# A change to a kernel

A Trainium2 kernel in raw Bass. Each change is traced through the code before it is run; then its result is given, and at the end why.

## The inputs

From the reference program:

~~~python
kernel_name = 'mk_adj_preln_d4_adj_r2_f3cd3f'
~~~

The reference program's inputs, by name, type and shape:

~~~text
x: float32 [2048, 512]
adj: float32 [2048, 2048]
L0_gnn_W_seq: float32 [512, 512]
L0_gnn_a1: float32 [32]
L0_gnn_a2: float32 [32]
L0_gnn_W_out: float32 [512, 512]
L0_gnn_b_out: float32 [512]
L1_gnn_W1: float32 [512, 64]
L1_gnn_W2: float32 [64, 64]
L1_gnn_W3: float32 [512, 64]
L1_gnn_U1_0: float32 [512, 512]
L1_gnn_U1_1: float32 [512, 512]
L1_gnn_U2_0: float32 [512, 512]
L1_gnn_U2_1: float32 [512, 512]
L1_gnn_gamma: float32 [512]
L1_gnn_beta: float32 [512]
L2_gnn_W: float32 [8, 512, 64]
L2_gnn_a1: float32 [8, 64]
L2_gnn_a2: float32 [8, 64]
L2_gnn_W1: float32 [256, 512]
L2_gnn_b1: float32 [256]
L2_gnn_W2: float32 [128, 256]
L2_gnn_b2: float32 [128]
L2_gnn_W3: float32 [256, 128]
L2_gnn_b3: float32 [256]
L2_gnn_W4: float32 [512, 256]
L2_gnn_b4: float32 [512]
L3_gnn_W_q: float32 [512, 512]
L3_gnn_b_q: float32 [512]
L3_gnn_W_k: float32 [512, 512]
L3_gnn_b_k: float32 [512]
L3_gnn_W_v: float32 [512, 512]
L3_gnn_b_v: float32 [512]
~~~

## The kernel

This version passes the check below. Parts that the changes do not touch are left out, as marked.

~~~python
from contextlib import ExitStack
import numpy as np
import concourse.bass as bass
from concourse import mybir
F32 = mybir.dt.float32
BF16 = mybir.dt.bfloat16
ALU = mybir.AluOpType
ACT = mybir.ActivationFunctionType
AX = mybir.AxisListType
N = 2048
D = 512
P = 128
NT = N // P
KC = D // P
PARTS = 3
EPS = 1e-5
# ... lines 17 to 26 stand in the diff
        for t in range(first, end):
            for lead, step in steps:
                if 0 <= t + lead < count:
                    step((t + lead) // 2, (t + lead) % 2)
# ... lines 31 to 54 left out
def cols(t, width):
    return bass.ds(t * width, width)
class Program:
# ... lines 58 to 71 left out
    def sb(self, name, shape, dt=F32):
        return self.ctx.enter_context(self.nc.sbuf_tensor(f"{name}_{self.n}", shape, dt))
    def ps(self, name, shape, dt=F32):
        return self.ctx.enter_context(self.nc.psum_tensor(f"{name}_{self.n}", shape, dt))
    def sem(self, name):
        sem = self.nc.alloc_semaphore(f"{name}_{self.n}")
        if not name.rstrip("01").endswith("stored"):
            self.sems.append(sem)
        return sem
    def passed(self, eng):
        eng.sem_inc(self.ticks, 1)
# ... lines 83 to 88 left out
        block = pr.block()
# ... lines 90 to 102 left out
    adjT = c["adjT"]
# ... lines 104 to 107 left out
        loaded = [pr.sem(f"loaded{u}") for u in range(2)]
        cast_done = pr.sem("cast_done")
        turn_done = pr.sem("turn_done")
        kept = pr.sem("kept")
        stored = pr.sem("stored")
        block = pr.block()
# ... lines 114 to 125 left out
        def _(dve):
            dve.sem_inc(cast_done, 2)
            with dve.Fori(0, NT // 2) as i:
                for u in range(2):
                    dve.wait_ge(loaded[u], 16 * i + 16)
                    dve.wait_ge(turn_done, 2 * i + u + 1)
                    nc.vector.tensor_copy(cast[u][:], raw[u][:]).then_inc(cast_done, 1)
# ... lines 133 to 143 left out
        def _(act):
            act.sem_inc(kept, 2)
            with act.Fori(0, NT // 2) as i:
                for u in range(2):
                    act.wait_ge(turn_done, 2 * i + u + 3)
                    nc.scalar.copy(adjT[:, :, cols(2 * i + u, P)], turned[u][:]).then_inc(kept, 1)
def reload_adjacency(pr, c, adjT_dram):
    with pr.stage():
        loaded = pr.sem("loaded")
        block = pr.block()
        @block.sync
        def _(sp):
            sp.dma_start(c["adjT"][:], adjT_dram.rearrange("(t p) n -> p t n", p=P)).then_inc(loaded, 16)
            sp.wait_ge(loaded, 16)
# ... lines 158 to 160 left out
        block = pr.block()
        @block.sync
        def _(sp):
            sp.dma_start(dst, src).then_inc(carried, 16)
            sp.wait_ge(carried, 16)
def norm_and_turn(pr, c, x_dram, h_dram=None):
# ... lines 167 to 176 left out
    turn_done, hT_done = pr.sem("turn_done"), pr.sem("hT_done")
# ... lines 178 to 184 left out
        link = Link(dve, order2, q * 2)
# ... lines 186 to 199 left out
        link = Link(dve, order, t)
# ... lines 201 to 213 left out
            ins = nc.tensor.transpose(turned[:, k, :], h[u][:, k * P:(k + 1) * P], c["id32"][:])
# ... lines 215 to 219 left out
    f.update(x=x, h=h, hT=hT, h_done=h_done, turn_done=turn_done, hT_done=hT_done, std_done=std_done,
             load=load, dve_stats=dve_stats, dve_norm=dve_norm, act_std=act_std, pe_turn=pe_turn, act_hT=act_hT)
# ... lines 222 to 235 left out
        block = pr.block()
        @block.sync
        def _(sp):
            sp.dma_start(wsb[:], w.rearrange("(k p) n -> p k n", p=P)).then_inc(w_loaded, 16)
            for v, a in enumerate((a1, a2)):
                sp.dma_start(arow[:, v, :], a.broadcast_to([P, D])).then_inc(a_loaded, 16)
            f["load"](sp)
        @block.gpsimd
        def _(pool):
            with pool.Fori(0, NT // 2) as i:
                for u in range(2):
                    pool.wait_ge(seq_done, 2 * i + u + 3)
                    pool.dma_start(seq_dram[cols(2 * i + u, P), :], seq[u][:]).then_inc(stored[u], 16)
            for u in range(2):
                pool.wait_ge(stored[u], 16 * (NT // 2))
# ... lines 251 to 273 left out
            pe.sem_inc(f["turn_done"], 2)
# ... lines 275 to 306 left out
        turn_done, rows_done, stored = pr.sem("turn_done"), pr.sem("rows_done"), pr.sem("stored")
        a, b = scores[:, 0], scores[:, 1]
        wide = top_all[:].unsqueeze(1).broadcast_to([P, NT, H])
        block = pr.block()
# ... lines 311 to 323 left out
        def _(pool):
            pool.wait_ge(top_done, 1)
            nc.gpsimd.partition_all_reduce(top_all[:], top[:], P, bass.bass_isa.ReduceOp.max).then_inc(all_done, 1)
        @block.tensor
        def _(pe):
            for t in range(NT):
                ins = nc.tensor.transpose(turned[:, t, :], scores[:, 0, t, :], c["id32"][:])
            ins.then_inc(turn_done, 1)
# ... lines 332 to 341 left out
        def _(sp):
            sp.wait_ge(rows_done, 1)
            sp.dma_start(arow_dram[0:H, :], rows[:]).then_inc(stored, 16)
            sp.wait_ge(stored, 16)
def heads_attend(pr, c, fac, seq_dram, arow_dram, hid_dram, H, DH, g, HG):
    nc = pr.nc
    adjT = c["adjT"]
    W = DH + 1
# ... lines 350 to 353 left out
    with pr.stage():
        R = pr.sb("R", [P, NT, PARTS, HG * 2 * W], BF16)
# ... lines 356 to 359 left out
            loaded, rest_done, hi_done = ([pr.sem(f"{n}{b}") for b in range(4)] for n in ("loaded", "rest_done", "hi_done"))
# ... lines 361 to 415 left out
                            nc.tensor.matmul(total[k][:], c["zero16"][:, 0:P], c["zero16"][:, 0:HG * W],
                                             start=True, stop=False, skip_group_check=True)
# ... lines 418 to 427 left out
                            nc.tensor.matmul(total[k][:], c["zero16"][:, 0:P], c["zero16"][:, 0:HG * W],
                                             start=False, stop=True, skip_group_check=True).then_inc(total_done, 1)
# ... lines 430 to 434 left out
        S = pr.sb("S", [P, NT, 2, W])
        q = pr.sb("q", [P, NT, W])
        den = pr.sb("den", [P, NT, 1])
        acc = [pr.ps(f"acc{k}", [P, per, 2, W]) for k in range(banks)]
# ... lines 439 to 442 left out
        block = pr.block()
# ... lines 444 to 518 left out
                    nc.tensor.matmul(acc[k][:].rearrange("p i v w -> p (i v w)"), c["zero16"][:, 0:P],
                                     c["zero16"][:, 0:per * 2 * W], start=True, stop=False, skip_group_check=True)
# ... lines 521 to 532 left out
                    nc.tensor.matmul(acc[k][:].rearrange("p i v w -> p (i v w)"), c["zero16"][:, 0:P],
                                     c["zero16"][:, 0:per * 2 * W], start=False, stop=True,
                                     skip_group_check=True).then_inc(sums_done, 1)
# ... lines 536 to 570 left out
        for buf, src, sem in loads:
# ... lines 572 to 586 left out
        turn_done, hT_done, prod_done, low_done, e_done, out_done, order, order2 = (
            pr.sem(n) for n in ("turn_done", "hT_done", "prod_done", "low_done", "e_done", "out_done", "order", "order_sum"))
        block = pr.block()
# ... lines 590 to 602 left out
        def _(pool):
            with pool.Fori(0, NT // 2) as i:
                for u in range(2):
                    pool.wait_ge(out_done, 2 * i + u + 3)
                    pool.dma_start(out_dram[cols(2 * i + u, P), :], y[u][:]).then_inc(stored[u], 16)
            for u in range(2):
                pool.wait_ge(stored[u], 16 * (NT // 2))
# ... lines 610 to 618 left out
                    ins = nc.tensor.transpose(turned[:, k, :], hid[u][:, k * P:(k + 1) * P], c["id32"][:])
                ins.then_inc(turn_done, 1)
            def product(i, u):
                t = 2 * i + u
                pe.wait_ge(hT_done, t + 3)
                pe.wait_ge(low_done, t + 1)
                for k in range(KC):
                    ins = nc.tensor.matmul(prod[u][:], hT[u][:, k, :], wsb[:, k, :], start=(k == 0), stop=(k == KC - 1))
                ins.then_inc(prod_done, 1)
# ... lines 628 to 664 left out
def features_keys(pr, c, x_dram, h_dram, w1, w2, w3, QW, K):
    nc = pr.nc
    with pr.stage():
        f = norm_and_turn(pr, c, x_dram)
        w1s, w3s, w2s = pr.sb("w1", [P, KC, 64]), pr.sb("w3", [P, KC, 64]), pr.sb("w2", [64, 64])
        qT = pr.sb("qT", [64, P])
# ... lines 671 to 674 left out
        kq_done, q_done, qw_done, copied = (pr.sem(n) for n in ("kq_done", "q_done", "qw_done", "copied"))
        block = pr.block()
        @block.sync
        def _(sp):
            sp.dma_start(w1s[:], w1.rearrange("(k p) n -> p k n", p=P)).then_inc(w_loaded, 16)
            sp.dma_start(w3s[:], w3.rearrange("(k p) n -> p k n", p=P)).then_inc(w_loaded, 16)
            sp.dma_start(w2s[:], w2).then_inc(w_loaded, 16)
            f["load"](sp)
        @block.gpsimd
        def _(pool):
            with pool.Fori(0, NT // 2) as i:
                for u in range(2):
                    pool.wait_ge(f["h_done"], 2 * i + u + 3)
                    pool.dma_start(h_dram[cols(2 * i + u, P), :], f["h"][u][:]).then_inc(stored[u], 16)
            for u in range(2):
                pool.wait_ge(stored[u], 16 * (NT // 2))
        @block.vector
        def _(dve):
            dve.sem_inc(f["h_done"], 2)
            in_chunks(dve, 2, lambda q: f["dve_stats"](dve, q),
                      lambda i, u: f["dve_norm"](dve, i, u, f["turn_done"], stored), lambda i, u: None)
        @block.tensor
        def _(pe):
            pe.sem_inc(f["turn_done"], 2)
            pe.sem_inc(kq_done, 2)
            pe.wait_ge(w_loaded, 48)
            def product(i, u):
# ... lines 702 to 708 left out
                ins.then_inc(kq_done, 1)
                pe.wait_ge(q_done, t + 1)
                pr.passed(pe)
                nc.tensor.matmul(qw[:], w2s[:], qT[:], start=True, stop=True).then_inc(qw_done, 1)
            one_ahead(pe, lambda i, u: f["pe_turn"](pe, i, u), product)
        @block.scalar
        def _(act):
            act.sem_inc(f["hT_done"], 2)
            def copy_out(i, u):
                t = 2 * i + u
                act.wait_ge(kq_done, t + 3)
                nc.scalar.copy(qT[:], kq[:, 1, :]).then_inc(q_done, 1)
                nc.scalar.copy(K[:, cols(t, P)], kq[:, 0, :])
                act.wait_ge(qw_done, t + 1)
                nc.scalar.copy(QW[:, cols(t, P)], qw[:]).then_inc(copied, 1)
            in_chunks(act, 1, lambda q: f["act_std"](act, q), lambda i, u: f["act_hT"](act, i, u, kq_done), copy_out)
# ... lines 725 to 770 stand in the diff
        xf_loaded, z_loaded, n_stored, z_stored = ([pr.sem(f"{n}{u}") for u in range(2)]
                                                   for n in ("xf_loaded", "z_loaded", "n_stored", "z_stored"))
        acc_done, new_done, turn_done, nT_done, prod_done, z_done, order = (
            pr.sem(n) for n in ("acc_done", "new_done", "turn_done", "nT_done", "prod_done", "z_done", "order_walk"))
# ... lines 775 to 780 stand in the diff
        @block.gpsimd
        def _(pool):
            with pool.Fori(0, NT // 2) as i:
                for u in range(2):
                    t = 2 * i + u
                    pool.wait_ge(new_done, t + 3)
                    pool.dma_start(xf_new[cols(t, P), :], new[u][:]).then_inc(n_stored[u], 16)
                    pool.wait_ge(z_done, t + 3)
                    pr.passed(pool)
                    pool.dma_start(z_new[cols(t, P), :], zo[u][:]).then_inc(z_stored[u], 16)
            for u in range(2):
                pool.wait_ge(n_stored[u], 16 * (NT // 2))
# ... lines 793 to 805 stand in the diff
                pe.wait_ge(new_done, t + 3)
                pe.wait_ge(nT_done, t + 2)
                for k in range(KC):
                    ins = nc.tensor.transpose(turned[:, k, :], new[u][:, k * P:(k + 1) * P], c["id32"][:])
                ins.then_inc(turn_done, 1)
                pe.wait_ge(nT_done, t + 3)
                pe.wait_ge(z_done, t + 2)
                for k in range(KC):
                    ins = nc.tensor.matmul(prod[:], nT[u][:, k, :], usb[:, k, :], start=(k == 0), stop=(k == KC - 1))
# ... lines 815 to 831 stand in the diff
                    t = 2 * i + u
                    act.wait_ge(turn_done, t + 3)
                    act.wait_ge(prod_done, t + 1)
# ... lines 835 to 857 stand in the diff
WIDTH = 9.94
def top_attention(pr, c, first, last, xa_dram, xa_new, z_dram, z_new, u2, QW, K, w1, w2, w3, QWn, Kn):
    nc = pr.nc
    G = 4
    NG = NT // G
# ... lines 863 to 869 stand in the diff
        w1s, w3s, w2s = pr.sb("w1", [P, KC, 64]), pr.sb("w3", [P, KC, 64]), pr.sb("w2", [64, 64])
        qs = [pr.sb(f"qs{u}", [64, P]) for u in range(G)]
        qT = pr.sb("qT", [64, P])
        ratio = pr.sb("ratio", [P, ALL])
        mx, nmx, S, goal, lo, th, F, hit, kept, low_sum, unres, thr = (
            pr.sb(n, [P, G]) for n in ("mx", "nmx", "S", "goal", "lo", "th", "F", "hit", "kept", "low_sum", "unres", "thr"))
        inv = [pr.sb(f"inv{u}", [P, G]) for u in range(2)]
        top8, sum8a, sum8b, in8 = (pr.sb(n, [P, G, 8]) for n in ("top8", "sum8a", "sum8b", "in8"))
        flag, flagT = pr.sb("flag", [P, 32]), pr.sb("flagT", [P, 32])
        flag1, flag4 = pr.sb("flag1", [P, 1]), pr.sb("flag4", [1, 4])
        flagi = pr.sb("flagi", [1, 1], mybir.dt.int32)
        z, zo, new, ys = ([pr.sb(f"{n}{u}", [P, D]) for u in range(2)] for n in ("z", "zo", "new", "ys"))
        nT = pr.sb("nT", [P, KC, P])
        zps = pr.ps("zps", [P, N])
        tw = [pr.ps(f"tw{u}", [P, 4, P]) for u in range(2)]
        o = pr.ps("o", [P, D])
        y = pr.ps("y", [P, D])
        w_loaded, x_loaded, steps_set = pr.sem("w_loaded"), pr.sem("x_loaded"), pr.sem("steps_set")
        z_loaded, n_stored, z_stored = ([pr.sem(f"{n}{u}") for u in range(2)] for n in ("z_loaded", "n_stored", "z_stored"))
        (qs_done, logits_done, logits_kept, max_done, exp_done, masked, inv_done, order, order2, order3, order4, turn_done, quad_done,
         pv_done, new_done, y_done, ys_done, z_done, kq_done, q_done, qw_done, copied) = (pr.sem(n) for n in (
# ... lines 891 to 897 stand in the diff
            with eng.Fori(0, NG // 2 - 1) as i:
                ahead(2 * i + 1, 1)
                behind(2 * i, 0)
# ... lines 901 to 906 left out
        def _(sp):
            sp.dma_start(w1s[:], w1.rearrange("(k p) n -> p k n", p=P)).then_inc(w_loaded, 16)
            sp.dma_start(w3s[:], w3.rearrange("(k p) n -> p k n", p=P)).then_inc(w_loaded, 16)
            sp.dma_start(w2s[:], w2).then_inc(w_loaded, 16)
            sp.dma_start(usb[:], u2.rearrange("(k p) n -> p k n", p=P)).then_inc(w_loaded, 16)
            sp.dma_start(Xa[:], xa_dram.rearrange("(t p) n -> p t n", p=P)).then_inc(x_loaded, 16)
            tile_loads(pr, [(z, lambda t: z_dram[cols(t, P), :], z_loaded)])(sp, [z_done])
        @block.gpsimd
        def _(pool):
# ... lines 916 to 919 left out
            with pool.Fori(0, NT // 2) as i:
                for u in range(2):
                    t = 2 * i + u
                    pool.wait_ge(new_done, t + 3)
                    pool.dma_start(xa_new[cols(t, P), :], new[u][:]).then_inc(n_stored[u], 16)
                    pool.wait_ge(ys_done, t + 3)
                    pool.wait_ge(z_loaded[u], 16 * i + 16)
                    pool.wait_ge(z_stored[u], 16 * i)
                    nc.gpsimd.tensor_tensor(zo[u][:], ys[u][:], z[u][:], ALU.add).then_inc(z_done, 1)
                    pool.wait_ge(z_done, t + 3)
                    pr.passed(pool)
                    pool.dma_start(z_new[cols(t, P), :], zo[u][:]).then_inc(z_stored[u], 16)
            for u in range(2):
                pool.wait_ge(n_stored[u], 16 * (NT // 2))
                pool.wait_ge(z_stored[u], 16 * (NT // 2))
        @block.tensor
        def _(pe):
            def logits(g, v):
                for u in range(G):
                    t = G * g + u
                    pe.wait_ge(qs_done, t + 1)
                    pe.wait_ge(logits_kept, t)
                    for n in range(4):
# ... lines 943 to 979 stand in the diff
            pe.wait_ge(w_loaded, 64)
            pe.wait_ge(x_loaded, 16)
            in_groups(pe, logits, values)
        @block.scalar
        def _(act):
            def keep_logits(g, v):
                for u in range(G):
                    nc.scalar.copy(qs[u][:], QW[:, cols(G * g + u, P)]).then_inc(qs_done, 1)
                for u in range(G):
                    t = G * g + u
                    act.wait_ge(logits_done, t + 1)
                    nc.scalar.copy(E[v][:, u, :], zps[:]).then_inc(logits_kept, 1)
            def exps(g, v):
                for u in range(G):
                    t = G * g + u
# ... lines 995 to 1022 stand in the diff
            act.sem_inc(new_done, 2)
            act.sem_inc(ys_done, 2)
            keep_logits(0, 0)
# ... lines 1026 to 1038 left out
        def _(dve):
            def halve(Ev, k, link):
                link(nc.vector.tensor_scalar(th[:], lo[:], ratio[:, bass.ds(k, 1)], None, ALU.mult))
                for u in range(G):
                    ins = nc.vector.scalar_tensor_tensor(out=junk[u], in0=Ev[:, u, :], scalar=th[:, u:u + 1],
                                                         in1=Ev[:, u, :], op0=ALU.is_ge, op1=ALU.mult,
                                                         accum_out=F[:, u:u + 1])
                link(ins)
                link(nc.vector.tensor_tensor(hit[:], F[:], goal[:], ALU.is_ge))
                link(nc.vector.tensor_tensor(hit[:], hit[:], th[:], ALU.mult))
                link(nc.vector.tensor_tensor(lo[:], lo[:], hit[:], ALU.max))
# ... lines 1050 to 1076 stand in the diff
                link(nc.vector.tensor_reduce(flag[:, 0:1], unres[:], AX.X, ALU.max))
# ... lines 1078 to 1084 stand in the diff
            HALVE, SINGLE, ANY = 5, 2 * G + 17, 8
            BODY = G + 3 + SINGLE + ANY + 1
# ... lines 1087 to 1099 stand in the diff
                    inner = Link(dve, order2, (g * first + k) * HALVE)
                    halve(Ev, k, inner)
                    assert inner.k == HALVE
                link(bracket_end(first))
# ... lines 1104 to 1106 left out
                with dve.If(any_unresolved(link)):
# ... lines 1108 to 1113 left out
                    with dve.If(any_unresolved(inner)):
                        with dve.Fori(first, ALL) as k:
                            halve(Ev, k, Link(dve, order4, (k - first) * HALVE))
                        rest = Link(dve, order4, (ALL - first) * HALVE)
# ... lines 1118 to 1125 left out
                for u in range(G):
                    ins = nc.vector.scalar_tensor_tensor(out=Ev[:, u, :], in0=Ev[:, u, :], scalar=thr[:, u:u + 1],
                                                         in1=Ev[:, u, :], op0=ALU.is_ge, op1=ALU.mult,
                                                         accum_out=kept[:, u:u + 1]).then_inc(masked, 1)
# ... lines 1130 to 1147 left out
        z_loaded, x_loaded, stored = pr.sem("z_loaded"), pr.sem("x_loaded"), [pr.sem(f"stored{u}") for u in range(2)]
        r_loaded, mv_done, std_done, out_done, order, order2 = (
            pr.sem(n) for n in ("r_loaded", "mv_done", "std_done", "out_done", "order", "order_stats"))
        block = pr.block()
        @block.sync
        def _(sp):
            sp.dma_start(rows[:, 0, :], gamma.broadcast_to([P, D])).then_inc(r_loaded, 16)
            sp.dma_start(rows[:, 1, :], beta.broadcast_to([P, D])).then_inc(r_loaded, 16)
            pair_loads(pr, sp, (z, z_dram, z_loaded), (x, x_dram, x_loaded))
        @block.gpsimd
        def _(pool):
            with pool.Fori(0, NT // 2) as i:
                for u in range(2):
                    pool.wait_ge(out_done, 2 * i + u + 3)
                    pool.dma_start(out_dram[cols(2 * i + u, P), :], y[u][:]).then_inc(stored[u], 16)
            for u in range(2):
                pool.wait_ge(stored[u], 16 * (NT // 2))
        @block.scalar
        def _(act):
            with act.Fori(0, NT // 2) as i:
                for u in range(2):
                    act.wait_ge(mv_done, 2 * i + u + 1)
                    nc.scalar.activation(std[u][:], mv[u][:, 1:2], ACT.Sqrt, bias=c["eps"][:, 0:1]).then_inc(std_done, 1)
# ... lines 1171 to 1207 left out
        low_done, e_done, elu_done, turn_done, hT_done, out_done, order, order2 = (
            pr.sem(n) for n in ("low_done", "e_done", "elu_done", "turn_done", "hT_done", "out_done", "order", "order_sum"))
        l_done = [pr.sem(f"l{k}_done") for k in range(1, 5)]
        r_done = [pr.sem(f"r{k}_done") for k in range(1, 4)]
        block = pr.block()
        @block.sync
        def _(sp):
            for dst, src in ((w1s, w1.rearrange("(k p) n -> p k n", p=P)), (w2s, w2.rearrange("(k p) n -> p k n", p=P)),
                             (w3s, w3), (w4s, w4.rearrange("(k p) n -> p k n", p=P)), (b1s, b1), (b2s, b2), (b3s, b3),
                             (b4s, b4.broadcast_to([P, D]))):
                sp.dma_start(dst[:], src).then_inc(w_loaded, 16)
            pair_loads(pr, sp, (hid, hid_dram, hid_loaded), (x, x_dram, x_loaded))
# ... lines 1220 to 1238 left out
                        ins = nc.tensor.transpose(turned[:, v, k, :], elu_out[u][:, v, k * P:(k + 1) * P], c["id32"][:])
# ... lines 1240 to 1316 left out
        qT = [pr.sb(f"qT{u}", [P, KC, P]) for u in range(2)]
# ... lines 1318 to 1320 left out
        q_done, k_done, v_done, q_out, k_out, v_out = (pr.sem(n) for n in ("q_done", "k_done", "v_done", "q_out", "k_out", "v_out"))
        block = pr.block()
        @block.sync
        def _(sp):
            for dst, src in zip(w, (wq, wk, wv)):
                sp.dma_start(dst[:], src.rearrange("(k p) n -> p k n", p=P)).then_inc(w_loaded, 16)
            sp.dma_start(bqs[:], bq).then_inc(w_loaded, 16)
            sp.dma_start(bks[:], bk).then_inc(w_loaded, 16)
            sp.dma_start(bvs[:], bv.broadcast_to([P, D])).then_inc(w_loaded, 16)
            f["load"](sp)
# ... lines 1331 to 1340 left out
        def _(dve):
            dve.sem_inc(f["h_done"], 2)
            dve.wait_ge(w_loaded, 96)
            def values(i, u):
                dve.wait_ge(v_done, 2 * i + u + 3)
                nc.vector.tensor_tensor(V[:, 2 * i + u, :], vp[:], bvs[:], ALU.add).then_inc(v_out, 1)
            in_chunks(dve, 2, lambda q: f["dve_stats"](dve, q), lambda i, u: f["dve_norm"](dve, i, u, f["turn_done"]), values)
        @block.tensor
        def _(pe):
            pe.sem_inc(f["turn_done"], 2)
# ... lines 1351 to 1387 left out
        qT = [pr.sb(f"qT{u}", [P, KC, P]) for u in range(2)]
# ... lines 1389 to 1392 left out
        mx, nmx, S, inv = ([pr.sb(f"{n}{u}", [P, 1]) for u in range(2)] for n in ("mx", "nmx", "S", "inv"))
        zps = pr.ps("zps", [P, N])
        tw = [pr.ps(f"tw{u}", [P, 4, P]) for u in range(2)]
# ... lines 1396 to 1398 left out
        z_done, z_read, max_done, exp_done, turn_done, quad_done, pv_done, out_done, order, order2 = (
            pr.sem(n) for n in ("z_done", "z_read", "max_done", "exp_done", "turn_done", "quad_done", "pv_done",
                                "out_done", "order", "order_result"))
        block = pr.block()
        @block.sync
        def _(sp):
            tile_loads(pr, [(qT, lambda t: q_dram[cols(t, P), :].rearrange("p (k n) -> p k n", n=P), q_loaded),
                            (a, lambda t: adj[cols(t, P), :], a_loaded),
                            (x, lambda t: x_dram[cols(t, P), :], x_loaded)])(sp, [z_done, out_done])
        @block.gpsimd
        def _(pool):
            with pool.Fori(0, NT // 2) as i:
                for u in range(2):
                    pool.wait_ge(out_done, 2 * i + u + 3)
                    pool.dma_start(out_dram[cols(2 * i + u, P), :], y[u][:]).then_inc(stored[u], 16)
            for u in range(2):
                pool.wait_ge(stored[u], 16 * (NT // 2))
# ... lines 1416 to 1433 left out
                        ins = nc.tensor.transpose(tw[q % 2][:, k, :], e[u][:, b * P:(b + 1) * P], c["id32"][:])
# ... lines 1435 to 1505 left out
    ins = {"x": a["x"], "adj": a["adj"]}
# ... lines 1507 to 1529 left out
def build(nc, ins, out, stop=99):
    pr = Program(nc)
    root = ExitStack()
    with root:
        def sb(name, shape, dt=F32):
            return root.enter_context(nc.sbuf_tensor(name, shape, dt))
        def dram(name, shape=(N, D), dt=F32):
            return nc.dram_tensor(name, list(shape), dt, kind="Internal").ap()
        c = dict(id32=sb("id32", [P, P]), id16=sb("id16", [P, P], BF16), ones16=sb("ones16", [P, 2], BF16),
                 zero16=sb("zero16", [P, 512], BF16), eps=sb("eps", [P, 1]))
# ... lines 1540 to 1543 left out
        h_dram, xf1, xf2, xa1, xa2 = (dram(n) for n in ("h_dram", "xf1", "xf2", "xa1", "xa2"))
        z1, z2, z3, z4 = (dram(n) for n in ("z1", "z2", "z3", "z4"))
        q_dram, keys_dram = dram("q_dram"), dram("keys_dram", [64, 2 * N])
        constants(pr, c)
        def heads_layer(x, w, a1, a2, H, DH, groups):
            with nc.sbuf_tensor(f"scores_{pr.n}", [P, 2, NT, H], F32) as scores, \
                    nc.sbuf_tensor(f"fac_{pr.n}", [P, 6, NT, H], F32) as fac:
# ... lines 1551 to 1554 left out
        with nc.sbuf_tensor("adjT", [P, NT, N], BF16) as adjT:
# ... lines 1556 to 1562 left out
            with nc.sbuf_tensor("keys", [64, 2, N], F32) as ks:
                features_keys(pr, c, x1, h_dram, *w, ks[:, 0], ks[:, 1])
                carry(pr, keys_dram, ks[:].rearrange("p v n -> p (v n)"))
            walk(pr, c, 0, h_dram, xf1, h_dram, z1, ins["l1_U1_0"])
            walk(pr, c, 1, xf1, xf2, z1, z2, ins["l1_U1_1"])
            if stop == 1:
# ... lines 1569 to 1575 stand in the diff
            return
        with nc.sbuf_tensor("adjT2", [P, NT, N], BF16) as adjT:
            c["adjT"] = adjT
# ... lines 1579 to 1583 left out
        with nc.sbuf_tensor("kT", [P, KC, N], F32) as kT, nc.sbuf_tensor("V", [P, NT, D], F32) as V:
# ... lines 1585 to 1591 left out
    ins = {k[3:]: nc.dram_tensor(k, v.shape, mybir.dt.from_np(v.dtype), kind="ExternalInput").ap()
           for k, v in arrays.items()}
# ... lines 1594 to 1597 left out
~~~

## The check

Each version is built for the chip and then run in the instruction-level simulator with its race detector on. The run must end, and the outputs must be finite and agree with the reference within bounds. A version can fail by a data race, a semaphore race, a deadlock, NaN or inf, wrong values, a read of memory that it has not written, or a refusal by the build. The simulator fills memory that was never written with NaN and refuses most reads of bytes that still belong to an earlier tile. The race detector takes semaphore waits and drains, with what follows from them, as order. Queue order serves between TensorE's matmuls and transposes, except in the row-tile case below; on another engine it does not order a compute instruction's write after an earlier compute instruction's read, whatever the distance. It also counts as data races, when nothing orders them, two engines on one PSUM bank and 32-partition quadrant, reads included; two matmuls from different row tiles of one tiling mode into one bank and quadrant; and two Pool instructions in which different Q7 cores both read or both write the same 16 partitions, the cores being counted from each operand's start partition. A wait on an engine's compute instruction covers its earlier compute instructions. Most reads of SBUF or PSUM bytes last written under another tensor's name are refused, padding included.

## Change 1, to the kernel above

~~~diff
--- before.py
+++ after.py
@@ -17,10 +17,14 @@
 class Link:
     def __init__(self, eng, sem, base=0):
         self.eng, self.sem, self.base, self.k = eng, sem, base, 0
-    def __call__(self, ins):
+    def signals(self, ins):
         self.k += 1
         ins.then_inc(self.sem, 1)
+    def __call__(self, ins):
+        self.signals(ins)
         self.eng.wait_ge(self.sem, self.base + self.k)
+    def upto(self, back):
+        self.eng.wait_ge(self.sem, self.base + self.k - back)
 def pipelined(eng, count, *steps):
     most = max(lead for lead, _ in steps)
     def straight(first, end):
@@ -725,46 +729,17 @@
 def walk(pr, c, s, xf_dram, xf_new, z_dram, z_new, u1):
     nc = pr.nc
     adjT = c["adjT"]
+    LAG = 1
     with pr.stage():
         XP = pr.sb("XP", [P, NT, PARTS, D], BF16)
-        with ExitStack() as split:
-            rest = [split.enter_context(nc.sbuf_tensor(f"rest{b}_{pr.n}", [P, D], F32)) for b in range(4)]
-            loaded, rest_done, cast_done = ([pr.sem(f"{n}{b}") for b in range(4)] for n in ("loaded", "rest_done", "cast_done"))
-            with nc.Block() as block:
-                @block.sync
-                def _(sp):
-                    for b in range(4):
-                        sp.dma_start(rest[b][:], xf_dram[cols(b, P), :]).then_inc(loaded[b], 16)
-                    with sp.Fori(1, NT // 4) as i:
-                        for b in range(4):
-                            sp.wait_ge(cast_done[b], i * PARTS)
-                            sp.dma_start(rest[b][:], xf_dram[cols(4 * i + b, P), :]).then_inc(loaded[b], 16)
-                @block.vector
-                def _(dve):
-                    with dve.Fori(0, NT // 4) as i:
-                        for pair in ((0, 1), (2, 3)):
-                            for p in range(1, PARTS):
-                                for b in pair:
-                                    dve.wait_ge(cast_done[b], i * PARTS + p)
-                                    nc.vector.tensor_tensor(rest[b][:], rest[b][:], XP[:, 4 * i + b, p - 1, :],
-                                                            ALU.subtract).then_inc(rest_done[b], 1)
-                @block.scalar
-                def _(act):
-                    with act.Fori(0, NT // 4) as i:
-                        for pair in ((0, 1), (2, 3)):
-                            for p in range(PARTS):
-                                for b in pair:
-                                    if p:
-                                        act.wait_ge(rest_done[b], i * (PARTS - 1) + p)
-                                    else:
-                                        act.wait_ge(loaded[b], 16 * i + 16)
-                                    nc.scalar.copy(XP[:, 4 * i + b, p, :], rest[b][:]).then_inc(cast_done[b], 1)
+        rest = [pr.sb(f"rest{b}", [P, D]) for b in range(4)]
+        loaded, rest_done, cast_done = ([pr.sem(f"{n}{b}") for b in range(4)] for n in ("loaded", "rest_done", "cast_done"))
         usb = pr.sb("u1", [P, KC, D])
         xf, z, new, zo = ([pr.sb(f"{n}{u}", [P, D]) for u in range(2)] for n in ("xf", "z", "new", "zo"))
         nT = [pr.sb(f"nT{u}", [P, KC, P]) for u in range(2)]
         inv = [pr.sb(f"inv{u}", [P, 1]) for u in range(2)]
-        acc = [pr.ps(f"acc{u}", [P, D]) for u in range(2)]
-        deg = [pr.ps(f"deg{u}", [P, 2]) for u in range(2)]
+        acc = [pr.ps(f"acc{b}", [P, D]) for b in range(4)]
+        deg = [pr.ps(f"deg{u}", [P, 2, 2]) for u in range(2)]
         turned = pr.ps("turned", [P, KC, P])
         prod = pr.ps("prod", [P, D])
         u_loaded = pr.sem("u_loaded")
@@ -775,6 +750,12 @@
         block = pr.block()
         @block.sync
         def _(sp):
+            for b in range(4):
+                sp.dma_start(rest[b][:], xf_dram[cols(b, P), :]).then_inc(loaded[b], 16)
+            with sp.Fori(1, NT // 4) as i:
+                for b in range(4):
+                    sp.wait_ge(cast_done[b], i * PARTS)
+                    sp.dma_start(rest[b][:], xf_dram[cols(4 * i + b, P), :]).then_inc(loaded[b], 16)
             sp.dma_start(usb[:], u1.rearrange("(k p) n -> p k n", p=P)).then_inc(u_loaded, 16)
             tile_loads(pr, [(xf, lambda t: xf_dram[cols(t, P), :], xf_loaded),
                             (z, lambda t: z_dram[cols(t, P), :], z_loaded)])(sp, [new_done, z_done])
@@ -793,13 +774,36 @@
                 pool.wait_ge(z_stored[u], 16 * (NT // 2))
         @block.tensor
         def _(pe):
-            def product(t, u):
+            def first_products():
+                for b in range(4):
+                    nc.tensor.matmul(acc[b][:], c["zero16"][:, 0:P], c["zero16"][:], start=True, stop=False, skip_group_check=True)
+                for u in range(2):
+                    nc.tensor.matmul(deg[u][:].rearrange("p i v -> p (i v)"), c["zero16"][:, 0:P], c["zero16"][:, 0:4],
+                                     start=True, stop=False, skip_group_check=True)
+                with pe.Fori(0, NT // 4) as i:
+                    for j in range(4):
+                        pe.wait_ge(cast_done[j], i * PARTS + PARTS)
+                        for b in range(4):
+                            lhs = adjT[:, 4 * i + j, b * P:(b + 1) * P]
+                            nc.tensor.matmul(deg[b % 2][:, b // 2, :], lhs, c["ones16"][:], start=False, stop=False,
+                                             skip_group_check=True)
+                            for p in range(PARTS):
+                                nc.tensor.matmul(acc[b][:], lhs, XP[:, 4 * i + j, p, :], start=False, stop=False,
+                                                 skip_group_check=True)
+                for u in range(2):
+                    nc.tensor.matmul(deg[u][:].rearrange("p i v -> p (i v)"), c["zero16"][:, 0:P], c["zero16"][:, 0:4],
+                                     start=False, stop=True, skip_group_check=True)
+                for b in range(4):
+                    nc.tensor.matmul(acc[b][:], c["zero16"][:, 0:P], c["zero16"][:], start=False, stop=True,
+                                     skip_group_check=True).then_inc(acc_done, 1)
+            def product(i, b):
+                t = 4 * i + b
                 pe.wait_ge(new_done, t + 1)
                 for j in range(NT):
                     lhs = adjT[:, j, cols(t, P)]
-                    nc.tensor.matmul(deg[u][:], lhs, c["ones16"][:], start=(j == 0), stop=(j == NT - 1))
+                    nc.tensor.matmul(deg[b % 2][:, b // 2, :], lhs, c["ones16"][:], start=(j == 0), stop=(j == NT - 1))
                     for p in range(PARTS):
-                        ins = nc.tensor.matmul(acc[u][:], lhs, XP[:, j, p, :], start=(j + p == 0),
+                        ins = nc.tensor.matmul(acc[b][:], lhs, XP[:, j, p, :], start=(j + p == 0),
                                                stop=(j == NT - 1 and p == PARTS - 1))
                 ins.then_inc(acc_done, 1)
             def project(t, u):
@@ -815,17 +819,27 @@
                 ins.then_inc(prod_done, 1)
             pe.sem_inc(turn_done, 2)
             pe.sem_inc(prod_done, 2)
+            first_products()
             pe.wait_ge(u_loaded, 16)
-            product(0, 0)
-            with pe.Fori(0, NT // 2 - 1) as i:
-                for u in range(2):
-                    product(2 * i + u + 1, 1 - u)
-                    project(2 * i + u, u)
-            product(NT - 1, 1)
-            project(NT - 2, 0)
-            project(NT - 1, 1)
+            for t in range(4 - LAG):
+                project(t, t % 2)
+            with pe.Fori(1, NT // 4) as i:
+                for b in range(4):
+                    product(i, b)
+                    project(4 * i + b - LAG, (b - LAG) % 2)
+            for t in range(NT - LAG, NT):
+                project(t, t % 2)
         @block.scalar
         def _(act):
+            with act.Fori(0, NT // 4) as i:
+                for pair in ((0, 1), (2, 3)):
+                    for p in range(PARTS):
+                        for b in pair:
+                            if p:
+                                act.wait_ge(rest_done[b], i * (PARTS - 1) + p)
+                            else:
+                                act.wait_ge(loaded[b], 16 * i + 16)
+                            nc.scalar.copy(XP[:, 4 * i + b, p, :], rest[b][:]).then_inc(cast_done[b], 1)
             act.sem_inc(nT_done, 2)
             with act.Fori(0, NT // 2) as i:
                 for u in range(2):
@@ -835,23 +849,30 @@
                     nc.scalar.copy(nT[u][:], turned[:]).then_inc(nT_done, 1)
         @block.vector
         def _(dve):
+            with dve.Fori(0, NT // 4) as i:
+                for pair in ((0, 1), (2, 3)):
+                    for p in range(1, PARTS):
+                        for b in pair:
+                            dve.wait_ge(cast_done[b], i * PARTS + p)
+                            nc.vector.tensor_tensor(rest[b][:], rest[b][:], XP[:, 4 * i + b, p - 1, :],
+                                                    ALU.subtract).then_inc(rest_done[b], 1)
             dve.sem_inc(new_done, 2)
             dve.sem_inc(z_done, 2)
-            with dve.Fori(0, NT // 2) as i:
-                for u in range(2):
-                    t = 2 * i + u
+            with dve.Fori(0, NT // 4) as i:
+                for b in range(4):
+                    t, u = 4 * i + b, b % 2
                     link = Link(dve, order, t * 3)
                     dve.wait_ge(acc_done, t + 1)
-                    link(nc.vector.tensor_scalar(inv[u][:], deg[u][:, 0:1], 1.0, 1e-12, ALU.add, ALU.max))
+                    link(nc.vector.tensor_scalar(inv[u][:], deg[u][:, b // 2, 0:1], 1.0, 1e-12, ALU.add, ALU.max))
                     link(nc.vector.reciprocal(inv[u][:], inv[u][:]))
-                    dve.wait_ge(xf_loaded[u], 16 * i + 16)
-                    dve.wait_ge(n_stored[u], 16 * i)
+                    dve.wait_ge(xf_loaded[u], 32 * i + 16 * (b // 2) + 16)
+                    dve.wait_ge(n_stored[u], 32 * i + 16 * (b // 2))
                     dve.wait_ge(turn_done, t + 1)
-                    link(nc.vector.tensor_tensor(new[u][:], acc[u][:], xf[u][:], ALU.add))
+                    link(nc.vector.tensor_tensor(new[u][:], acc[b][:], xf[u][:], ALU.add))
                     nc.vector.tensor_scalar(new[u][:], new[u][:], inv[u][:, 0:1], None, ALU.mult).then_inc(new_done, 1)
                     dve.wait_ge(prod_done, t + 3)
-                    dve.wait_ge(z_loaded[u], 16 * i + 16)
-                    dve.wait_ge(z_stored[u], 16 * i)
+                    dve.wait_ge(z_loaded[u], 32 * i + 16 * (b // 2) + 16)
+                    dve.wait_ge(z_stored[u], 32 * i + 16 * (b // 2))
                     nc.vector.tensor_tensor(zo[u][:], prod[:], z[u][:], ALU.add).then_inc(z_done, 1)
 P_TOP = 0.9
 ALL = 24
@@ -863,7 +884,7 @@
     with pr.stage():
         Xa = pr.sb("Xa", [P, NT, D])
         E = [pr.sb(f"E{u}", [P, G, N]) for u in range(2)]
-        below = [pr.sb(f"below{u}", [P, N]) for u in range(2)]
+        below = [pr.sb(f"below{u}", [P, N]) for u in range(3)]
         junk = [below[k // 2][:].bitcast(BF16)[:, (k % 2) * N:(k % 2 + 1) * N] for k in range(4)]
         WT = [pr.sb(f"WT{u}", [P, NT, P]) for u in range(2)]
         usb = pr.sb("u2", [P, KC, D])
@@ -891,7 +912,12 @@
              "qs_done", "logits_done", "logits_kept", "max_done", "exp_done", "masked", "inv_done", "order_group",
              "order_rounds", "order_next8", "order_rest", "turn_done", "quad_done", "pv_done", "new_done", "y_done", "ys_done", "z_done",
              "kq_done", "q_done", "qw_done", "copied"))
-        QUADS = NT // 4 + 1
+        QUADS = NT // 4
+        PLACES = G * (QUADS + 1)
+        def weights_at(u, q):
+            return q if u == 0 else QUADS * (u + 1) + u - 1 - QUADS + q
+        def result_at(u):
+            return min(QUADS * (u + 2) + u, PLACES - 1)
         block = pr.block()
         def in_groups(eng, ahead, behind):
             ahead(0, 0)
@@ -943,37 +969,45 @@
                         ins = nc.tensor.matmul(zps[:, n * 512:(n + 1) * 512], qs[u][:], K[:, n * 512:(n + 1) * 512],
                                                start=True, stop=True)
                     ins.then_inc(logits_done, 1)
+            def turn_weights(g, v, u):
+                pe.wait_ge(masked, G * g + u + 1)
+                for q in range(QUADS):
+                    at = weights_at(u, q)
+                    pe.wait_ge(quad_done, g * PLACES + at + 1)
+                    for k in range(4):
+                        b = 4 * q + k
+                        ins = nc.tensor.transpose(tw[at % 2][:, k, :], E[v][:, u, b * P:(b + 1) * P], c["id32"][:])
+                    ins.then_inc(turn_done, 1)
             def values(g, v):
+                turn_weights(g, v, 0)
                 for u in range(G):
                     t = G * g + u
-                    pe.wait_ge(masked, t + 1)
-                    for q in range(4):
-                        pe.wait_ge(quad_done, t * QUADS + q + 1)
-                        for k in range(4):
-                            b = 4 * q + k
-                            ins = nc.tensor.transpose(tw[(u * QUADS + q) % 2][:, k, :], E[v][:, u, b * P:(b + 1) * P], c["id32"][:])
-                        ins.then_inc(turn_done, 1)
                     pe.wait_ge(copied, t)
-                    for q in range(4):
-                        pe.wait_ge(quad_done, t * QUADS + q + 3)
+                    for q in range(QUADS):
+                        pe.wait_ge(quad_done, g * PLACES + weights_at(u, q) + 3)
                         for j in range(4 * q, 4 * q + 4):
                             ins = nc.tensor.matmul(o[:], WT[u % 2][:, j, :], Xa[:, j, :], start=(j == 0), stop=(j == NT - 1))
                     ins.then_inc(pv_done, 1)
+                    if u + 1 < G:
+                        turn_weights(g, v, u + 1)
+                    at = result_at(u)
                     pe.wait_ge(new_done, t + 3)
+                    pe.wait_ge(quad_done, g * PLACES + at + 1)
                     for k in range(KC):
-                        ins = nc.tensor.transpose(tw[(u * QUADS + 4) % 2][:, k, :], new[u % 2][:, k * P:(k + 1) * P], c["id32"][:])
+                        ins = nc.tensor.transpose(tw[at % 2][:, k, :], new[u % 2][:, k * P:(k + 1) * P], c["id32"][:])
                     ins.then_inc(turn_done, 1)
-                    pe.wait_ge(quad_done, (t + 1) * QUADS + 2)
-                    pe.wait_ge(ys_done, t + 2)
-                    for k in range(KC):
-                        ins = nc.tensor.matmul(y[:], nT[:, k, :], usb[:, k, :], start=(k == 0), stop=(k == KC - 1))
-                    ins.then_inc(y_done, 1)
+                    pe.wait_ge(quad_done, g * PLACES + at + 3)
                     if not last:
                         for w, ws in enumerate((w3s, w1s)):
                             for k in range(KC):
                                 ins = nc.tensor.matmul(o[0:64, w * P:(w + 1) * P], ws[:, k, :], nT[:, k, :],
                                                        start=(k == 0), stop=(k == KC - 1))
                         ins.then_inc(kq_done, 1)
+                    pe.wait_ge(ys_done, t + 2)
+                    for k in range(KC):
+                        ins = nc.tensor.matmul(y[:], nT[:, k, :], usb[:, k, :], start=(k == 0), stop=(k == KC - 1))
+                    ins.then_inc(y_done, 1)
+                    if not last:
                         pe.wait_ge(q_done, t + 1)
                         pr.passed(pe)
                         nc.tensor.matmul(o[0:64, 2 * P:3 * P], w2s[:], qT[:], start=True, stop=True).then_inc(qw_done, 1)
@@ -995,28 +1029,35 @@
                     act.wait_ge(max_done, t + 1)
                     nc.scalar.activation(E[v][:, u, :], E[v][:, u, :], ACT.Exp, bias=nmx[:, u:u + 1],
                                          accum_out=S[:, u:u + 1]).then_inc(exp_done, 1)
+            def copy_weights(g, u):
+                for q in range(QUADS):
+                    at = weights_at(u, q)
+                    act.wait_ge(turn_done, g * PLACES + at + 1)
+                    nc.scalar.copy(WT[u % 2][:, 4 * q:4 * q + 4, :], tw[at % 2][:]).then_inc(quad_done, 1)
             def serve(g, v):
                 act.wait_ge(inv_done, g + 1)
+                copy_weights(g, 0)
                 for u in range(G):
                     t = G * g + u
-                    for q in range(4):
-                        act.wait_ge(turn_done, t * QUADS + q + 1)
-                        nc.scalar.copy(WT[u % 2][:, 4 * q:4 * q + 4, :], tw[(u * QUADS + q) % 2][:]).then_inc(quad_done, 1)
                     act.wait_ge(pv_done, t + 1)
                     act.wait_ge(n_stored[u % 2], (G // 2 * g + u // 2) * 16)
-                    ins = nc.scalar.activation(new[u % 2][:], o[:], ACT.Copy, scale=inv[v][:, u:u + 1]).then_inc(new_done, 1)
-                    act.wait_ge(turn_done, (t + 1) * QUADS)
-                    nc.scalar.copy(nT[:], tw[(u * QUADS + 4) % 2][:]).then_inc(quad_done, 1)
+                    nc.scalar.activation(new[u % 2][:], o[:], ACT.Copy, scale=inv[v][:, u:u + 1]).then_inc(new_done, 1)
+                    if last:
+                        act.wait_ge(new_done, t + 3)
+                        act.sem_inc(copied, 1)
+                    if u + 1 < G:
+                        copy_weights(g, u + 1)
+                    at = result_at(u)
+                    act.wait_ge(turn_done, g * PLACES + at + 1)
+                    nc.scalar.copy(nT[:], tw[at % 2][:]).then_inc(quad_done, 1)
+                    if not last:
+                        act.wait_ge(kq_done, t + 1)
+                        nc.scalar.copy(Kn[:, cols(t, P)], o[0:64, 0:P])
+                        nc.scalar.copy(qT[:], o[0:64, P:2 * P]).then_inc(q_done, 1)
                     act.wait_ge(y_done, t + 1)
                     act.wait_ge(z_done, t + 1)
                     nc.scalar.copy(ys[u % 2][:], y[:]).then_inc(ys_done, 1)
-                    if last:
-                        act.wait_ge(new_done, t + 3)
-                        act.sem_inc(copied, 1)
-                    else:
-                        act.wait_ge(kq_done, t + 1)
-                        nc.scalar.copy(Kn[:, cols(t, P)], o[0:64, 0:P])
-                        nc.scalar.copy(qT[:], o[0:64, P:2 * P]).then_inc(q_done, 1)
+                    if not last:
                         act.wait_ge(qw_done, t + 1)
                         nc.scalar.copy(QWn[:, cols(t, P)], o[0:64, 2 * P:3 * P]).then_inc(copied, 1)
             act.sem_inc(quad_done, 2)
@@ -1050,27 +1091,35 @@
             def bracket_end(halvings):
                 return nc.vector.tensor_scalar(th[:], lo[:], float(np.exp(WIDTH / 2 ** halvings)) * (1 + 1e-6), None, ALU.mult)
             def single_out(Ev, link):
-                for u in range(G):
-                    link(nc.vector.scalar_tensor_tensor(out=below[u % 2][:], in0=Ev[:, u, :], scalar=th[:, u:u + 1],
-                                                        in1=Ev[:, u, :], op0=ALU.is_lt, op1=ALU.mult,
-                                                        accum_out=low_sum[:, u:u + 1]))
-                    pr.passed(dve)
-                    link(nc.vector.max(top8[:, u, :], below[u % 2][:]))
-                link(nc.vector.tensor_copy(sum8a[:, :, 0:1], top8[:, :, 0:1]))
+                for u in range(G + 1):
+                    if u < G:
+                        if u >= 3:
+                            link.upto(1)
+                        link.signals(nc.vector.scalar_tensor_tensor(out=below[u % 3][:], in0=Ev[:, u, :],
+                                                                    scalar=th[:, u:u + 1], in1=Ev[:, u, :],
+                                                                    op0=ALU.is_lt, op1=ALU.mult,
+                                                                    accum_out=low_sum[:, u:u + 1]))
+                    if u > 0:
+                        link.upto(1 if u < G else 0)
+                        pr.passed(dve)
+                        link.signals(nc.vector.max(top8[:, u - 1, :], below[(u - 1) % 3][:]))
+                link.upto(0)
+                link.signals(nc.vector.tensor_copy(sum8a[:, :, 0:1], top8[:, :, 0:1]))
                 link(nc.vector.tensor_tensor(sum8a[:, :, 1:8], top8[:, :, 1:8], top8[:, :, 0:7], ALU.add))
-                link(nc.vector.tensor_copy(sum8b[:, :, 0:2], sum8a[:, :, 0:2]))
+                link.signals(nc.vector.tensor_copy(sum8b[:, :, 0:2], sum8a[:, :, 0:2]))
                 link(nc.vector.tensor_tensor(sum8b[:, :, 2:8], sum8a[:, :, 2:8], sum8a[:, :, 0:6], ALU.add))
-                link(nc.vector.tensor_copy(sum8a[:, :, 0:4], sum8b[:, :, 0:4]))
-                link(nc.vector.tensor_tensor(sum8a[:, :, 4:8], sum8b[:, :, 4:8], sum8b[:, :, 0:4], ALU.add))
+                link.signals(nc.vector.tensor_copy(sum8a[:, :, 0:4], sum8b[:, :, 0:4]))
+                link.signals(nc.vector.tensor_tensor(sum8a[:, :, 4:8], sum8b[:, :, 4:8], sum8b[:, :, 0:4], ALU.add))
                 link(nc.vector.tensor_tensor(F[:], goal[:], S[:], ALU.subtract))
                 link(nc.vector.tensor_tensor(F[:], F[:], low_sum[:], ALU.add))
                 link(nc.vector.tensor_tensor(in8[:], sum8a[:], F[:].unsqueeze(2).broadcast_to([P, G, 8]), ALU.is_lt))
-                link(nc.vector.tensor_copy(unres[:].unsqueeze(2), in8[:, :, 7:8]))
+                link.signals(nc.vector.tensor_copy(unres[:].unsqueeze(2), in8[:, :, 7:8]))
+                link.signals(nc.vector.tensor_copy(sum8b[:, :, 0:1], top8[:, :, 0:1]))
                 link(nc.vector.tensor_scalar(in8[:, :, 0:7], in8[:, :, 0:7], -4.0, 4.0, ALU.mult, ALU.add))
-                link(nc.vector.tensor_tensor(sum8b[:, :, 1:8], in8[:, :, 0:7], top8[:, :, 1:8], ALU.max))
-                link(nc.vector.tensor_copy(sum8b[:, :, 0:1], top8[:, :, 0:1]))
+                link.signals(nc.vector.tensor_tensor(sum8b[:, :, 1:8], in8[:, :, 0:7], top8[:, :, 1:8], ALU.max))
+                link.signals(nc.vector.tensor_scalar(F[:], F[:], 0.0, None, ALU.is_le))
+                link.upto(1)
                 link(nc.vector.tensor_reduce(thr[:], sum8b[:], AX.X, ALU.min))
-                link(nc.vector.tensor_scalar(F[:], F[:], 0.0, None, ALU.is_le))
                 link(nc.vector.tensor_tensor(F[:], F[:], th[:], ALU.mult))
                 link(nc.vector.tensor_tensor(thr[:], thr[:], F[:], ALU.max))
             def any_unresolved(link):
@@ -1078,7 +1127,7 @@
                 link(nc.vector.transpose(flagT[:], flag[:]))
                 link(nc.vector.tensor_reduce(flag1[:], flagT[:], AX.X, ALU.max))
                 for q in range(4):
-                    link(nc.vector.tensor_copy(flag4[0:1, q:q + 1], flag1[32 * q:32 * q + 1, :]))
+                    (link if q == 3 else link.signals)(nc.vector.tensor_copy(flag4[0:1, q:q + 1], flag1[32 * q:32 * q + 1, :]))
                 link(nc.vector.tensor_reduce(flagi[:], flag4[:], AX.X, ALU.max))
                 pr.passed(dve)
                 return dve.value_load(flagi[0:1, 0:1], min_val=0, max_val=1) > 0
@@ -1087,13 +1136,15 @@
             def search(g, v):
                 Ev = E[v]
                 link = Link(dve, order, g * BODY)
-                for u in range(G):
-                    t = G * g + u
-                    dve.wait_ge(logits_kept, t + 1)
-                    link(nc.vector.tensor_reduce(mx[:, u:u + 1], Ev[:, u, :], AX.X, ALU.max))
-                    nc.vector.tensor_scalar(nmx[:, u:u + 1], mx[:, u:u + 1], -1.0, None, ALU.mult).then_inc(max_done, 1)
+                for u in range(G + 1):
+                    if u < G:
+                        dve.wait_ge(logits_kept, G * g + u + 1)
+                        link.signals(nc.vector.tensor_reduce(mx[:, u:u + 1], Ev[:, u, :], AX.X, ALU.max))
+                    if u > 0:
+                        link.upto(1 if u < G else 0)
+                        nc.vector.tensor_scalar(nmx[:, u - 1:u], mx[:, u - 1:u], -1.0, None, ALU.mult).then_inc(max_done, 1)
                 dve.wait_ge(exp_done, G * (g + 1))
-                link(nc.vector.memset(lo[:], float(np.exp(-WIDTH))))
+                link.signals(nc.vector.memset(lo[:], float(np.exp(-WIDTH))))
                 link(nc.vector.tensor_scalar(goal[:], S[:], P_TOP, None, ALU.mult))
                 pr.passed(dve)
                 with dve.Fori(0, first) as k:
@@ -1569,7 +1620,7 @@
                 return
         with nc.sbuf_tensor("keys2", [64, 4, N], F32) as ks:
             carry(pr, ks[:, 0:2, :].rearrange("p v n -> p (v n)"), keys_dram)
-            top_attention(pr, c, 8, False, h_dram, xa1, z2, z3, ins["l1_U2_0"], ks[:, 0], ks[:, 1], *w, ks[:, 2], ks[:, 3])
+            top_attention(pr, c, 7, False, h_dram, xa1, z2, z3, ins["l1_U2_0"], ks[:, 0], ks[:, 1], *w, ks[:, 2], ks[:, 3])
             top_attention(pr, c, 10, True, xa1, xa2, z3, z4, ins["l1_U2_1"], ks[:, 2], ks[:, 3], *w, None, None)
         norm_add(pr, c, z4, x1, x2, ins["gamma"], ins["beta"])
         if stop == 2:
~~~

### Trace

1. Hunks in order.
- `Link`: `signals` increments without waiting; `upto(back)` waits `base + k - back`.
- `walk` allocations: `rest` becomes stage-long; `acc` has four tiles; `deg` is two `[P, 2, 2]` tiles.
- `walk` SP, ACT and DVE: the split loops move into the main block.
- `walk` PE: `first_products` fills tiles 0 to 3 while the split runs; `product(i, b)` and `project` run with `LAG = 1`.
- `walk` DVE: `Fori(0, NT // 4)` with four tiles a trip.
- `top_attention`: `below` has three buffers; places are numbered by `weights_at` and `result_at`; PE and ACT turn the next weights early; kq comes before y.
- DVE `single_out`, `any_unresolved`, `search`: fewer waits.
- `build`: `first` goes from 8 to 7.

2. PSUM in `walk`. `acc` takes 4 banks, `deg` 2, `turned` 1, `prod` 1: eight, the whole of PSUM, if each tile has a bank. The former tiny `deg` tiles already stood before the bank-sized `turned`, which matmul writes cannot let straddle. Eight fits.

3. SBUF in `walk`: adjT 65536 + XP 49152 + rest 8192 + usb 8192 + eight row tiles 16384 + nT 4096 = 151552 bytes, far below 208 KiB.

4. The removed inner block also ended with every cast finished. What replaces it? PE has `pe.wait_ge(cast_done[j], i * PARTS + PARTS)`: 3 for i=0, 12 for i=3, each meaning part 2 of tile 4i+j is written. ACT writes parts 0, 1, 2 in order, so all three are covered. Later `product` calls read XP after these same waits. SP reloads `rest[b]` at `i * PARTS`, after the last cast read it. DVE's in-place subtraction waits for the cast that read the old value.

5. Written bits. The Trainium skill's PSUM page says a starting matmul clears bits over the bank and the written quadrants. Does a `deg` pair in one bank get hurt? In `first_products` one start covers all four columns with zeros, then every matmul is `start=False`, so both pairs accumulate. In `product`, t=4 starts on `deg[0]` slot 0 and clears slot 1's bits; slot 1 held tile 2. `pe.wait_ge(new_done, t + 1)` is 5, with 2 preset, so tiles 0, 1, 2 are finished. Slot 1 is written afresh at t=6, whose wait of 7 covers tile 4 in slot 0.

6. Bank conflicts with DVE. During t=4 DVE may read tile 3: `acc[3]` and `deg[1]`. PE writes `acc[0]` and `deg[0]`. At t=5 the wait of 6 covers tile 3, freeing `deg[1]`. For the first four tiles the `deg` stops precede the `acc` stops, and `acc_done` 1 covers both; DVE reads `acc[0]` while PE closes `acc[1]`, another bank.

7. Progress in `walk`. PE: project 0, 1, 2; product 4, project 3; ... product 15, project 14; project 15. DVE tile t needs `acc_done` t+1 and then `prod_done` t+3, the projection of t. Project 3 needs new of tile 3, whose `acc_done` 4 came from `first_products` and whose predecessor needs project 2, already issued. DVE at tile 4 needs product 4, issued before project 3. No cycle.

8. Counts: `32 * i + 16 * (b // 2) + 16` for t=4i+b equals 16*(t//2)+16; t=15 gives 128, eight loads. `inv[u]` is rewritten at t+2 after `prod_done` of t, which follows PE's wait on `new_done`, so the earlier read is ordered.

9. `top_attention` space: Xa 32768, E 65536, below 24576, WT 16384, usb 8192, w tiles 2304, qs and qT 2560, row tiles 16384, nT 2048, keys2 32768, constants 1800, smalls about 1100: about 206400 against about 212,800. More than 5 KiB remains.

10. Places: weights 0 at 0..3, weights 1 at 4..7, result 0 at 8, weights 2 at 9..12, result 1 at 13, weights 3 at 14..17, result 2 at 18, result 3 at min(23, 19)=19. Issue order on PE and on ACT is the same. With `quad_done` preset to 2, `at + 1` means place at-2 has been copied out, so `tw[at % 2]` is free; 20 is even, so parity holds across groups.

11. Does ACT overwrite `WT` under PE? `copy_weights(g, u + 1)` writes the buffer read by pv of u-1; ACT has waited `pv_done` of u. `nT` at tile t follows `y_done` of t-1, and kq now precedes y on PE, so both readers are covered.

12. Bank `o`: kq follows `new_done` t+3. Kn's copy precedes qT's on ACT, so `q_done` covers both reads before qw writes `o`. Next pv waits `copied`; in the last layer that increment follows a wait on the activation that read `o`. y uses its own bank and `ys_done` t+2 covers the previous copy.

13. PE/ACT deadlock? Turning place 6 needs place 4 copied; ACT reaches it after pv_done, the n_stored wait and the activation, none needing later PE work. ACT takes kq_done, then y_done, then qw_done, the PE order.

14. `single_out` counts: A0=1, A1=2, max0=3, A2=4, max1=5, A3=6, max2=7, max3=8. Is `below[0]` reused too early? Before A3 `upto(1)` waits 4, past max0 at 3. max1 waits 3 (A1=2), max2 waits 5 (A2=4), max3 waits 7 (A3=6). All cover.

15. The remaining seventeen: after `upto(0)` come 9 and 10 on disjoint columns, 11 and 12 likewise, 13 and 14 closed by 15's wait. 18 reads `in8` column 7 while 20 writes columns 0 to 6: distinct bytes. 19 is covered by 20's wait; 21 by `upto(1)` at k=22; 22 by 23's wait. Total 25 = `2 * G + 17`.

16. `any_unresolved`: three plus four plus one is 8; the last copy's wait covers the other three. `search`: mx is 4, and nmx of u-1 follows `upto(1)`, the last one `upto(0)`; ACT keeps all four logits before `exps`, so delaying `max_done` blocks nothing. BODY is unchanged.

17. `first=7` widens the final bracket to exp(9.94/128), about 1.08. Rows with more than eight values go to the conditional path. Its body is partly left out, as is any reset of its semaphores; the printed part continues halving from `first` to `ALL`.

18. Weighing: no fault is certain or possible on the printed lines. The riskiest new access is A3 writing `below[0]` behind max0, closed by `link.upto(1)` under `u >= 3`. Residual doubt lies in the unseen fallback being taken more often. The forecast is a pass.

Verdict before the run: it passes the check (chance of passing: 83 in 100).

### Result

The version passed the check.

## Why change 1 passed

A near version failed with a data race:

~~~text
PsumBankConflict: PSUM bank conflict (core 0): DVE READ(deg0_10) and the earlier PE WRITE(deg0_10) both use PSUM bank 4, partitions 0-31, and nothing orders them: the earlier instruction is PE instruction #15021 and engine DVE is only synchronized with PE instructions through #15004.
Prior Instruction I-7146 :  PE Matmult out=[dt.float32@deg0_10_set:[[4, 128], [1, 2]]] in=[dt.bfloat16@ones16_set:[[2, 128], [1, 2]], dt.bfloat16@adjT_set:R[PE_tmp_7144][[32768, 128], [1, 128]]] start_tensor_calc=False stop_tensor_calc=False tile_size=(128, 128) tile_position=(0, 0) 
[cut]
~~~

From that version to this one:

~~~diff
--- before.py
+++ after.py
@@ -730,5 +730,5 @@
     nc = pr.nc
     adjT = c["adjT"]
-    LAG = 2
+    LAG = 1
     with pr.stage():
         XP = pr.sb("XP", [P, NT, PARTS, D], BF16)
@@ -799,5 +799,5 @@
             def product(i, b):
                 t = 4 * i + b
-                pe.wait_ge(new_done, t)
+                pe.wait_ge(new_done, t + 1)
                 for j in range(NT):
                     lhs = adjT[:, j, cols(t, P)]
@@ -822,6 +822,6 @@
             first_products()
             pe.wait_ge(u_loaded, 16)
-            project(0, 0)
-            project(1, 1)
+            for t in range(4 - LAG):
+                project(t, t % 2)
             with pe.Fori(1, NT // 4) as i:
                 for b in range(4):
~~~

The place most easily broken is the two `deg` tiles. `deg[b % 2][:, b // 2, :]` puts tiles t and t-2 in one PSUM bank, so product t must not start before DVE has read tile t-2's degree. Tile k raises `new_done` to k+3 (2 preset). In the passing version `pe.wait_ge(new_done, t + 1)` therefore covers tile t-2, whose linked `inv` read of `deg` comes earlier. The tile still possibly being read, t-1, lies in the other `deg` tile and another `acc` bank.

The near version waited only for t, which covers tile t-3. With `LAG = 2`, the preceding project(t-3) waits for the same value. So at t=4 PE could write `deg[0]` while DVE read tile 2 there, in another slot of the same bank. The message gives this shape: a DVE read and a PE write of `deg0_10`, bank 4, DVE synchronized only through #15004 against write #15021. The tile pair is likely; the message does not name it.

With `LAG = 1`, project(t-2) precedes product t on PE, and its `pe.wait_ge(new_done, t + 3)` has the same value for that tile, so the order is enforced twice. The rule, two engines on one bank and quadrant, is in the message and in the Trainium skill's PSUM page, where disjoint columns still collide and the chip raises an error.

The trace in hindsight. The forecast was right. Steps 5 and 6 decided it: the wait of 5 at t=4 covers tiles 0, 1 and 2, and the wait of 6 at t=5 covers tile 3. Step 18 named A3 on `below[0]` as the riskiest access; the near run shows `deg` as the fragile place.

Step 17 is false in "Rows with more than eight values go to the conditional path": `unres` copies column 7 of `in8`, set only where `sum8a`'s last sum is still below `F`. More than eight values alone do not suffice.

The recounted byte sums, places and link counts agree. Step 2 guessed one bank per tile; bank 4 for `deg0_10` fits `acc` in banks 0 to 3. Steps 16 and 17 partly rested on left-out lines. The pass settles the doubt about the fallback for this check's inputs only.

To carry over. When a change packs results of two loop trips into one PSUM bank, work out which tile the writer's semaphore wait covers, preset included, and check that it reaches the last tile read from that bank, not only the same columns.
